# A change to a kernel

A Trainium2 kernel in Tile for eight cores. Each change is traced through the code before it is run; then its result is given, and at the end why.

## The inputs

From the reference program:

~~~python
kernel_name = 'mk_conv_seq_d1_conv_nchw256_40551f'
~~~

The reference program's inputs, by name, type and shape, before any split over the cores:

~~~text
x: bfloat16 [16, 256, 96, 96]
L0_conv_prototypes: bfloat16 [1, 16, 256]
L0_conv_pos_embed: bfloat16 [1, 256, 64, 64]
L0_conv_q_w: bfloat16 [256, 256]
L0_conv_q_b: bfloat16 [256]
L0_conv_k_w: bfloat16 [256, 256]
L0_conv_k_b: bfloat16 [256]
L0_conv_v_w: bfloat16 [256, 256]
L0_conv_v_b: bfloat16 [256]
L0_conv_out_w: bfloat16 [256, 256]
L0_conv_out_b: bfloat16 [256]
L0_conv_dw_w: bfloat16 [256, 1, 3, 3]
L0_conv_bn_g: bfloat16 [256]
L0_conv_bn_b: bfloat16 [256]
L0_conv_bn_mean: bfloat16 [256]
L0_conv_bn_var: bfloat16 [256]
L0_conv_gn_g: bfloat16 [256]
L0_conv_gn_b: bfloat16 [256]
~~~

## The kernel

This version passes the check below.

~~~python
import numpy as np
import ml_dtypes
import concourse.bass as bass
from concourse import mybir
from concourse.expressions_rust import smax, smin
from concourse.libnrt import PhysicalAddress
from concourse.replica_groups import get_dma_mask_from_physical, logical_to_physical_core_id
BF = mybir.dt.bfloat16
F32 = mybir.dt.float32
ACT = mybir.ActivationFunctionType
ALU = mybir.AluOpType
AX = mybir.AxisListType
ET = mybir.EngineType
NCORES = 8
B, C, H, W, P = 16, 256, 96, 96, 16
HW = H * W
NA = 2
SR = H // NCORES
SP_ = SR * W
NS = 4
EPS = 1e-5
SCALE = C ** -0.5
def input_shard_spec():
    return {}
def _consts():
    ident = np.eye(128, dtype=np.float32)
    s0 = np.zeros((128, 98), np.float32)
    s1 = np.zeros((128, 98), np.float32)
    for w in range(96):
        s0[w, w + 1] = 1
        s1[w, w] = 1
    u6 = np.zeros((128, 96), np.float32)
    for w in range(96):
        k, r = divmod(w, 3)
        for j, v in {0: ((2 * k - 1, 1), (2 * k, 5)), 1: ((2 * k, 3), (2 * k + 1, 3)),
                     2: ((2 * k + 1, 5), (2 * k + 2, 1))}[r]:
            u6[min(max(j, 0), 63), w] += v
    e = np.zeros((128, 2, 192), np.float32)
    mo = np.zeros((128, 2), np.float32)
    for j in range(2):
        for r in range(4):
            dy = r - j
            for p in range(P):
                if 0 <= dy <= 2:
                    e[dy * 3 + 0, j, r * 16 + p] = 1
                    e[dy * 3 + 1, j, 64 + r * 16 + p] = 1
                    e[dy * 3 + 2, j, 128 + r * 16 + p] = 1
                if dy == 1:
                    mo[64 + r * 16 + p, j] = 1
    cb = np.concatenate([ident, s0, s1, u6, e.reshape(128, 384)], axis=1).astype(ml_dtypes.bfloat16)
    blk = np.kron(np.eye(4, dtype=np.float32), np.ones((32, 32), np.float32)) / (32.0 * HW)
    cf = np.concatenate([blk, mo], axis=1).astype(np.float32)
    m = np.ones((8, 14), np.float32)
    m[0, 0] = 0
    m[7, 13] = 0
    return cb, cf, m
def kernel(tc, ins, outs):
    nc = tc.nc
    out = outs[0]
    x = ins["x"]
    I = {k[len("L0_conv_"):]: v for k, v in ins.items() if k.startswith("L0_conv_")}
    cbn, cfn, mn = _consts()
    cb_d = nc.inline_tensor(cbn, name="cst_b")
    cf_d = nc.inline_tensor(cfn, name="cst_f")
    m_d = nc.inline_tensor(mn, name="cst_m")
    from contextlib import ExitStack
    with ExitStack() as es:
        sb = es.enter_context(tc.sbuf_pool(name="sb", bufs=1))
        wk = es.enter_context(tc.sbuf_pool(name="wk", bufs=2))
        pcv = es.enter_context(tc.psum_pool(name="pcv", bufs=2))
        py = es.enter_context(tc.psum_pool(name="py", bufs=2))
        pm = es.enter_context(tc.psum_pool(name="pm", bufs=2))
        pid = nc.sync.partition_id()
        slots = [sb.tile([128, HW], BF, name=f"slot{k}") for k in range(NS)]
        xB = [sb.tile([128, 2, HW], BF, name=f"xB{j}") for j in range(2)]
        xA = [sb.tile([128, 2, 14, W], BF, name=f"xA{b}") for b in range(NA)]
        stx = [sb.tile([128, 4], F32, name=f"stx{b}") for b in range(NA)]
        rst = [sb.tile([128, 8, 4], F32, name=f"rst{b}") for b in range(NA)]
        plm = sb.tile([96, SR * 16], BF, name="plm")
        PLB = sb.tile([96, 8, SR * 16], BF, name="PLB")
        cb = sb.tile([128, cbn.shape[1]], BF, name="cb")
        cf = sb.tile([128, cfn.shape[1]], F32, name="cf")
        mA = sb.tile([96, 14], F32, name="mA")
        prot = sb.tile([16, C], BF, name="prot")
        kw = sb.tile([128, 2, C], BF, name="kw")
        qw = sb.tile([128, 2, C + 1], BF, name="qw")
        vw = sb.tile([128, 2, C], BF, name="vw")
        ow = sb.tile([128, 2, C], BF, name="ow")
        dwr = sb.tile([128, 2, 9], BF, name="dwr")
        obr = sb.tile([1, C], BF, name="obr")
        posA = sb.tile([128, 2, 10, 64], BF, name="posA")
        names = ["k_b", "v_b", "bn_g", "bn_b", "bn_mean", "bn_var", "gn_g", "gn_b"]
        vc = sb.tile([128, len(names), 2], BF, name="vc")
        ident, S0, S1, U6 = cb[:, 0:128], cb[0:96, 128:226], cb[0:96, 226:324], cb[0:64, 324:420]
        E = [cb[0:9, 420 + 192 * j:612 + 192 * j] for j in range(2)]
        blk, mo = cf[:, 0:128], [cf[:, 128 + j:129 + j] for j in range(2)]
        xr = x.rearrange("b (h p) r w -> b p h r w", p=128)
        posr = I["pos_embed"].rearrange("o (h p) i j -> (o p) h i j", p=128)
        w2 = lambda n: I[n].rearrange("(h p) e -> p h e", p=128)
        v2 = lambda n: I[n].rearrange("(h p) -> p h", p=128)
        nc.sync.dma_start(out=prot[:], in_=I["prototypes"][0])
        nc.sync.dma_start(out=kw[:], in_=w2("k_w"))
        nc.sync.dma_start(out=qw[:, :, 0:C], in_=w2("q_w"))
        nc.scalar.dma_start(out=cb[:], in_=cb_d[:, :])
        with nc.allow_non_contiguous_dma("vectors"):
            nc.gpsimd.dma_start(out=qw[:, :, C], in_=v2("q_b"))
            for i, n in enumerate(names):
                nc.gpsimd.dma_start(out=vc[:, i, :], in_=v2(n))
            nc.gpsimd.dma_start(out=obr[:], in_=I["out_b"].rearrange("(o c) -> o c", o=1))
            nc.scalar.dma_start(out=dwr[:], in_=I["dw_w"].rearrange("(h p) o a b -> p h (o a b)", p=128))
        def load_strip(b):
            top = smax(pid * SR - 1, 0)
            bot = smin(pid * SR + SR, H - 1)
            nc.sync.dma_start(out=xA[b][:, :, 1:13, :], in_=xr[b][:, :, bass.ds(pid * SR, SR), :])
            nc.sync.dma_start(out=xA[b][:, :, 0:1, :], in_=xr[b][:, :, bass.ds(top, 1), :])
            nc.sync.dma_start(out=xA[b][:, :, 13:14, :], in_=xr[b][:, :, bass.ds(bot, 1), :])
        nc.sync.dma_start(out=posA[:, :, 1:9, :], in_=posr[:, :, bass.ds(pid * 8, 8), :])
        nc.sync.dma_start(out=posA[:, :, 0:1, :], in_=posr[:, :, bass.ds(smax(pid * 8 - 1, 0), 1), :])
        nc.sync.dma_start(out=posA[:, :, 9:10, :], in_=posr[:, :, bass.ds(smin(pid * 8 + 8, 63), 1), :])
        load_strip(0)
        nc.scalar.dma_start(out=vw[:], in_=w2("v_w"))
        nc.scalar.dma_start(out=ow[:], in_=w2("out_w"))
        nc.scalar.dma_start(out=cf[:], in_=cf_d[:, :])
        nc.sync.dma_start(out=mA[:], in_=m_d[bass.ds(pid, 1), :].broadcast_to([96, 14]))
        load_strip(1)
        for j in range(2):
            for hf in range(2):
                eng = nc.gpsimd if j == 0 else nc.vector
                eng.memset(xB[j][:, hf, :].bitcast(F32), 0.0)
        for j in range(2):
            bsrc = xr.rearrange("b p h r w -> b p h (r w)")[bass.ds(smin(pid * 2 + j, B - 1), 1)]
            for q in range(4):
                cs = slice(q * 24 * W, (q + 1) * 24 * W)
                nc.sync.dma_start(out=xB[j][:, :, cs], in_=bsrc[0][:, :, cs] if False else bsrc[:, :, :, cs].rearrange("o p h f -> (o p) h f"),
                                  cond=pid > 0)
        def rsqrt(v, n, tag):
            I32 = mybir.dt.int32
            y = wk.tile([128, n], F32, name="ry" + tag)
            t = wk.tile([128, n], F32, name="rt" + tag)
            nc.vector.tensor_scalar(out=y[:].bitcast(I32), in0=v.bitcast(I32), scalar1=1, scalar2=None, op0=ALU.arith_shift_right)
            nc.vector.tensor_scalar(out=y[:].bitcast(I32), in0=y[:].bitcast(I32), scalar1=-1.0, scalar2=float(0x5F3759DF), op0=ALU.mult, op1=ALU.add)
            for _ in range(3):
                nc.vector.tensor_tensor(out=t[:], in0=y[:], in1=y[:], op=ALU.mult)
                nc.vector.scalar_tensor_tensor(out=t[:], in0=t[:], scalar=-0.5, in1=v, op0=ALU.mult, op1=ALU.mult)
                nc.vector.scalar_tensor_tensor(out=y[:], in0=t[:], scalar=1.5, in1=y[:], op0=ALU.add, op1=ALU.mult)
            return y
        ones = sb.tile([1, 128], BF, name="ones")
        nc.vector.memset(ones[:], 1.0)
        kb_bc = sb.tile([128, 2, 16], BF, name="kb_bc")
        vb_bc = sb.tile([128, 2, 128], BF, name="vb_bc")
        for h in range(2):
            nc.vector.tensor_copy(out=kb_bc[:, h, :], in_=vc[:, 0, h:h + 1].broadcast_to([128, 16]))
            nc.vector.tensor_copy(out=vb_bc[:, h, :], in_=vc[:, 1, h:h + 1].broadcast_to([128, 128]))
        protT = sb.tile([128, 2, 16], BF, name="protT")
        for h in range(2):
            t = pm.tile([128, 16], BF, name="pm")
            nc.tensor.transpose(t[:], prot[:, h * 128:(h + 1) * 128], ident[0:16, 0:16])
            nc.vector.tensor_copy(out=protT[:, h, :], in_=t[:])
        Msb = sb.tile([128, 2, C + 1], BF, name="Msb")
        for h in range(2):
            t = pm.tile([128, C + 1], F32, name="pm")
            for d in range(2):
                nc.tensor.matmul(t[:], lhsT=kw[:, d, h * 128:(h + 1) * 128], rhs=qw[:, d, :], start=d == 0, stop=d == 1)
            nc.vector.tensor_copy(out=Msb[:, h, :], in_=t[:])
        AT = sb.tile([128, 2, 16], BF, name="AT")
        a0 = sb.tile([1, 16], BF, name="a0")
        for h in range(3):
            n, cs = (128, slice(h * 128, (h + 1) * 128)) if h < 2 else (1, slice(C, C + 1))
            t = pm.tile([128, 16], F32, name="pm")
            for d in range(2):
                nc.tensor.matmul(t[0:n, :], lhsT=Msb[:, d, cs], rhs=protT[:, d, :], start=d == 0, stop=False)
            for d in range(2):
                nc.tensor.matmul(t[0:n, :], lhsT=qw[:, d, cs], rhs=kb_bc[:, d, :], start=False, stop=d == 1)
            nc.vector.tensor_scalar(out=AT[:, h, :] if h < 2 else a0[:], in0=t[0:n, :], scalar1=SCALE, scalar2=None, op0=ALU.mult)
        t = pm.tile([64, 10, 16], F32, name="pm")
        for i in range(10):
            for h in range(2):
                nc.tensor.matmul(t[:, i, :], lhsT=posA[:, h, i, :], rhs=AT[:, h, :], start=h == 0, stop=False)
            nc.tensor.matmul(t[:, i, :], lhsT=ones[:, 0:64], rhs=a0[:], start=False, stop=True)
        GA = sb.tile([64, 160], BF, name="GA")
        nc.vector.tensor_copy(out=GA[:], in_=t[:].rearrange("p i q -> p (i q)"))
        t = pm.tile([96, 160], F32, name="pm")
        nc.tensor.matmul(t[:], lhsT=U6, rhs=GA[:], start=True, stop=True)
        t6 = sb.tile([96, 5, 2, 16], F32, name="t6")
        nc.vector.tensor_scalar(out=t6[:].rearrange("p a b q -> p (a b q)"), in0=t[:], scalar1=1.0 / 36, scalar2=None, op0=ALU.mult)
        t3 = sb.tile([96, 4, 16], F32, name="t3")
        nc.vector.tensor_scalar(out=t3[:], in0=t6[:, 1:5, 0, :], scalar1=3.0, scalar2=None, op0=ALU.mult)
        PLA = sb.tile([96, 15, 16], F32, name="PLA")
        plv = PLA[:].rearrange("p (k r) q -> p k r q", r=3)
        nc.vector.scalar_tensor_tensor(out=plv[:, :, 0, :], in0=t6[:, :, 0, :], scalar=5.0, in1=t6[:, :, 1, :], op0=ALU.mult, op1=ALU.add)
        nc.vector.scalar_tensor_tensor(out=plv[:, :, 1, :], in0=t6[:, :, 1, :], scalar=5.0, in1=t6[:, :, 0, :], op0=ALU.mult, op1=ALU.add)
        nc.vector.scalar_tensor_tensor(out=plv[:, 0:4, 2, :], in0=t6[:, 0:4, 1, :], scalar=3.0, in1=t3[:], op0=ALU.mult, op1=ALU.add)
        nc.vector.tensor_copy(out=plm[:], in_=PLA[:, 1:13, :].rearrange("p r q -> p (r q)"))
        owT = sb.tile([128, 2, C], BF, name="owT")
        for d in range(2):
            t = pm.tile([128, 2, 128], BF, name="pm")
            for c in range(2):
                nc.tensor.transpose(t[:, c, :], ow[:, c, d * 128:(d + 1) * 128], ident)
            nc.scalar.copy(out=owT[:, d, :], in_=t[:].rearrange("p c q -> p (c q)"))
        M2 = sb.tile([128, 2, C], BF, name="M2")
        for h in range(2):
            t = pm.tile([128, C], F32, name="pm")
            for d in range(2):
                nc.tensor.matmul(t[:], lhsT=vw[:, d, h * 128:(h + 1) * 128], rhs=owT[:, d, :], start=d == 0, stop=d == 1)
            nc.scalar.copy(out=M2[:, h, :], in_=t[:])
        t = pm.tile([128, C], F32, name="pm")
        protR = sb.tile([128, 2, 8, 16], BF, name="protR")
        for h in range(2):
            nc.vector.tensor_copy(out=protR[:, h], in_=protT[:, h:h + 1, :].broadcast_to([128, 8, 16]))
        for d in range(2):
            nc.tensor.matmul(t[:], lhsT=protR[:, d].rearrange("p a q -> p (a q)"), rhs=M2[:, d, :], start=d == 0, stop=False)
        for d in range(2):
            nc.tensor.matmul(t[:], lhsT=vb_bc[:, d, :], rhs=owT[:, d, :], start=False, stop=False)
        nc.tensor.matmul(t[:], lhsT=ones[:], rhs=obr[:], start=False, stop=True)
        VR = sb.tile([128, C], F32, name="VR")
        nc.vector.tensor_copy(out=VR[:], in_=t[:])
        vf = sb.tile([128, len(names), 2], F32, name="vf")
        nc.vector.tensor_copy(out=vf[:], in_=vc[:])
        inv = sb.tile([128, 2], F32, name="inv")
        beta = sb.tile([128, 2], F32, name="beta")
        nc.vector.tensor_scalar(out=inv[:], in0=vf[:, 5, :], scalar1=EPS, scalar2=None, op0=ALU.add)
        nc.vector.tensor_tensor(out=inv[:], in0=rsqrt(inv[:], 2, "2")[:], in1=vf[:, 2, :], op=ALU.mult)
        nc.vector.tensor_tensor(out=beta[:], in0=inv[:], in1=vf[:, 4, :], op=ALU.mult)
        nc.vector.tensor_tensor(out=beta[:], in0=vf[:, 3, :], in1=beta[:], op=ALU.subtract)
        dws = sb.tile([128, 2, 9], BF, name="dws")
        dwT = sb.tile([9, C], BF, name="dwT")
        for h in range(2):
            nc.vector.tensor_scalar(out=dws[:, h, :], in0=dwr[:, h, :], scalar1=inv[:, h:h + 1], scalar2=None, op0=ALU.mult)
            t = pm.tile([9, 128], BF, name="pm")
            nc.tensor.transpose(t[:], dws[:, h, :], ident)
            nc.vector.tensor_copy(out=dwT[:, h * 128:(h + 1) * 128], in_=t[:])
        W1, W2, WO = [], [], []
        for j in range(2):
            w1 = sb.tile([128, C], BF, name=f"w1_{j}")
            wo2 = sb.tile([128, C], BF, name=f"w2_{j}")
            t = pm.tile([128, 2, C], F32, name="pm")
            nc.tensor.matmul(t[:, 0, :], lhsT=E[j][:, 0:128], rhs=dwT[:], start=True, stop=True)
            nc.tensor.matmul(t[0:64, 1, :], lhsT=E[j][:, 128:192], rhs=dwT[:], start=True, stop=True)
            nc.vector.tensor_tensor(out=w1[:], in0=t[:, 0, :], in1=VR[:], op=ALU.mult)
            nc.vector.tensor_tensor(out=wo2[0:64, :], in0=t[0:64, 1, :], in1=VR[0:64, :], op=ALU.mult)
            nc.vector.tensor_scalar(out=wo2[64:128, :], in0=VR[64:128, :], scalar1=mo[j][64:128, :], scalar2=None, op0=ALU.mult)
            W1.append(w1)
            W2.append(wo2)
        def softmax(xt, rows, pl, attn_out, mask=None):
            n = len(rows)
            lg = pm.tile([96, n, 16], F32, name="pm")
            for r in range(n):
                for h in range(2):
                    nc.tensor.matmul(lg[:, r, :], lhsT=rows[r][h], rhs=AT[:, h, :], start=h == 0, stop=h == 1)
            L = wk.tile([96, 24, 16], F32, name="L")
            s = wk.tile([96, 24], F32, name="s")
            nc.vector.tensor_tensor(out=L[:, 0:n], in0=lg[:], in1=pl, op=ALU.add)
            nc.vector.tensor_reduce(out=s[:, 0:n], in_=L[:, 0:n], axis=AX.X, op=ALU.max)
            nc.vector.tensor_tensor(out=L[:, 0:n], in0=L[:, 0:n], in1=s[:, 0:n].unsqueeze(2).broadcast_to([96, n, 16]), op=ALU.subtract)
            nc.scalar.activation(out=L[:, 0:n], in_=L[:, 0:n], func=ACT.Exp)
            r_ = wk.tile([96, 24], F32, name="rr")
            nc.vector.tensor_reduce(out=r_[:, 0:n], in_=L[:, 0:n], axis=AX.X, op=ALU.add)
            nc.vector.reciprocal(out=r_[:, 0:n], in_=r_[:, 0:n])
            if mask is not None:
                nc.vector.tensor_tensor(out=r_[:, 0:n], in0=r_[:, 0:n], in1=mask, op=ALU.mult)
            nc.vector.tensor_tensor(out=attn_out, in0=L[:, 0:n], in1=r_[:, 0:n].unsqueeze(2).broadcast_to([96, n, 16]), op=ALU.mult)
        def im2col(attn, im, g0, ng):
            t = pm.tile([128, ng, 98], F32, name="pm")
            for g in range(ng):
                a = attn[:, 2 * (g0 + g):2 * (g0 + g) + 4, :].rearrange("p r q -> p (r q)")
                nc.tensor.matmul(t[0:64, g, :], lhsT=a, rhs=S0, start=True, stop=True)
                nc.tensor.matmul(t[64:128, g, :], lhsT=a, rhs=S1, start=True, stop=True)
            nc.scalar.copy(out=im[:, g0:g0 + ng, :], in_=t[:])
        def conv(im, h, xv, g0, ng, sums, si):
            hs = slice(h * 128, (h + 1) * 128)
            n = ng * W
            cv = pcv.tile([128, 2, 512], F32, name="cv")
            yps = []
            for j in range(2):
                yp = py.tile([128, 512], F32, name="yp")
                yps.append(yp)
                i0 = im[:, g0:g0 + ng, 0:96]
                nc.tensor.matmul(cv[:, j, 0:n], lhsT=W1[j][:, hs], rhs=i0, start=True, stop=False)
                nc.tensor.matmul(yp[:, 0:n], lhsT=ident, rhs=xv[:, g0:g0 + ng, j, :], start=True, stop=False)
                nc.tensor.matmul(cv[:, j, 0:n], lhsT=W2[j][0:64, hs], rhs=im[0:64, g0:g0 + ng, 2:98], start=False, stop=True)
                nc.tensor.matmul(yp[:, 0:n], lhsT=W2[j][64:128, hs], rhs=im[64:128, g0:g0 + ng, 0:96], start=False, stop=True)
            g = wk.tile([128, 2, 384], BF, name="g")
            nc.scalar.activation(out=g[:, :, 0:n], in_=cv[:, :, 0:n], func=ACT.Gelu, bias=beta[:, h:h + 1])
            for j in range(2):
                nc.vector.scalar_tensor_tensor(
                    out=xv[:, g0:g0 + ng, j, :], in0=yps[j][:, 0:n].rearrange("p (g w) -> p g w", w=W), scalar=1.0,
                    in1=g[:, j, 0:n].rearrange("p (g w) -> p g w", w=W), op0=ALU.mult, op1=ALU.add,
                    accum_out=sums[:, si + j:si + j + 1])
        def affine(tot, h):
            sc = wk.tile([128, 4], F32, name="sc")
            nc.vector.tensor_copy(out=sc[:, 0:2], in_=tot)
            nc.vector.scalar_tensor_tensor(out=sc[:, 2:3], in0=sc[:, 0:1], scalar=sc[:, 0:1], in1=sc[:, 1:2], op0=ALU.mult, op1=ALU.subtract)
            nc.vector.tensor_scalar(out=sc[:, 2:3], in0=sc[:, 2:3], scalar1=-1.0, scalar2=0.0, op0=ALU.mult, op1=ALU.max)
            nc.vector.tensor_scalar(out=sc[:, 2:3], in0=sc[:, 2:3], scalar1=EPS, scalar2=None, op0=ALU.add)
            nc.vector.tensor_tensor(out=sc[:, 2:3], in0=rsqrt(sc[:, 2:3], 1, "1")[:], in1=vf[:, 6, h:h + 1], op=ALU.mult)
            nc.vector.tensor_tensor(out=sc[:, 3:4], in0=sc[:, 0:1], in1=sc[:, 2:3], op=ALU.mult)
            nc.vector.tensor_tensor(out=sc[:, 3:4], in0=vf[:, 7, h:h + 1], in1=sc[:, 3:4], op=ALU.subtract)
            return sc
        junk = sb.tile([128, 24 * W], BF, name="junk")
        yA = [xA[b][:, :, 1:13, :].rearrange("p h r w -> p h (r w)") for b in range(NA)]
        nsem = NS + 1 + 1 + NA + 7 * 2 * NA
        grp = [list(range(8))]
        with tc.collective(replica_groups=grp, shared_outs=[PLB[:], *(r[:] for r in rst), *(s[:] for s in slots)], sems=nsem) as cc:
            s_pl, s_credit = cc.sems[0], cc.sems[1]
            s_st = cc.sems[2:2 + NA]
            s_slot = cc.sems[2 + NA:2 + NA + NS]
            s_a = cc.sems[2 + NA + NS:]
            inc = cc.remote_dma_broadcast_einops(PLB[:], plm[:], remote_sem=s_pl, repeat="R p f -> S p R f")
            cc.wait_inc(s_pl, inc, acquire=[PLB[:]])
            attnA, imA, sumA = [], [], []
            for b in range(NA):
                at = sb.tile([96, 14, 16], BF, name=f"attnA{b}")
                softmax(xA[b], [[xA[b][:, h, r, :] for h in range(2)] for r in range(14)], PLA[:, 0:14, :], at[:], mask=mA[:])
                attnA.append(at)
            for b in range(NA):
                im = sb.tile([128, 6, 98], BF, name=f"imA{b}")
                im2col(attnA[b], im, 0, 3)
                im2col(attnA[b], im, 3, 3)
                sums = sb.tile([128, 8], F32, name=f"sumA{b}")
                for h in range(2):
                    xv = xA[b][:, h, 1:13, :].rearrange("p (g j) w -> p g j w", j=2)
                    for q in range(2):
                        conv(im, h, xv, 3 * q, 3, sums, h * 4 + q * 2)
                    nc.scalar.activation(out=junk[:, 0:SP_], in_=xA[b][:, h, 1:13, :].rearrange("p r w -> p (r w)"), func=ACT.Square,
                                         accum_out=stx[b][:, 2 * h + 1:2 * h + 2])
                    nc.vector.tensor_reduce(out=stx[b][:, 2 * h:2 * h + 1], in_=sums[:, 4 * h:4 * h + 4], axis=AX.X, op=ALU.add)
            def finish_strip(b):
                tot = wk.tile([128, 4], F32, name="tot")
                nc.vector.tensor_reduce(out=tot[:], in_=rst[b][:].rearrange("p r k -> p k r"), axis=AX.X, op=ALU.add)
                t = pm.tile([128, 4], F32, name="pm")
                nc.tensor.matmul(t[:], lhsT=blk, rhs=tot[:], start=True, stop=True)
                for h in range(2):
                    sc = affine(t[:, 2 * h:2 * h + 2], h)
                    nc.vector.tensor_scalar(out=yA[b][:, h, :], in0=yA[b][:, h, :],
                                            scalar1=sc[:, 2:3], scalar2=sc[:, 3:4], op0=ALU.mult, op1=ALU.add)
            outr = out.rearrange("b (h p) r w -> b h p (r w)", p=128)
            def route(arm, to):
                src = arm.pa.phys
                dst = logical_to_physical_core_id(arm.logical - arm.logical % 8 + to)
                pa = PhysicalAddress.from_phys(dst, node_id=arm.node_id_4)
                return dict(pid=pa.pnc, routing_id=pa.rid), get_dma_mask_from_physical(src % 128, dst)
            def mask_from(arm, frm):
                src = logical_to_physical_core_id(arm.logical - arm.logical % 8 + frm)
                return get_dma_mask_from_physical(src, arm.pa.phys % 128)
            def arm_strip(arm, b):
                rank = arm.logical % 8
                if rank:
                    to, m = route(arm, 0)
                    for h in range(2):
                        cc.remote_dma(slots[(2 * b + h) % NS][:, rank * SP_:(rank + 1) * SP_], yA[b][:, h, :],
                                      remote_sem=s_a[(b * 2 + h) * 7 + rank - 1], dma_engine_mask=m, **to)
                else:
                    for r in range(8):
                        for h in range(2):
                            k = (2 * b + h) % NS
                            cs = slice(r * SP_, (r + 1) * SP_)
                            if r == 0:
                                src = yA[b][:, h, :]
                            else:
                                src = slots[k][:, cs]
                                cc.wait_inc(s_a[(b * 2 + h) * 7 + r - 1], mask_from(arm, r).bit_count(), acquire=[src])
                            nc.sync.dma_start(out=outr[b, h][:, cs], in_=src)
            units = [(j, h, s) for j in range(2) for h in range(2) for s in range(1, 8)]
            def arm_units(arm, us):
                rank = arm.logical % 8
                if rank:
                    to, m = route(arm, 0)
                    for u in us:
                        j, h, s = units[u]
                        if s != rank:
                            continue
                        cc.wait_inc(s_credit, 1, block_collective=True)
                        cc.remote_dma(slots[u % NS][:], xB[j][:, h, :], remote_sem=s_slot[u % NS], dma_engine_mask=m, **to)
                else:
                    for u in us:
                        j, h, s = units[u]
                        to, m = route(arm, s)
                        cc.remote_sem_update(s_credit, dma_engine_mask=m & -m, release=[slots[u % NS][:]], **to)
                        cc.wait_inc(s_slot[u % NS], mask_from(arm, s).bit_count(), acquire=[slots[u % NS][:]])
                        nc.sync.dma_start(out=outr[NA + 2 * (s - 1) + j, h], in_=slots[u % NS][:])
            def stats_send(b):
                inc = cc.remote_dma_broadcast_einops(rst[b][:], stx[b][:], remote_sem=s_st[b], repeat="R p f -> S p R f")
                cc.wait_inc(s_st[b], inc, acquire=[rst[b][:]])
            stats_send(0)
            finish_strip(0)
            for arm in tc.SwitchCoreId([ET.Pool, ET.SP]):
                arm_strip(arm, 0)
            stats_send(1)
            finish_strip(1)
            for j in range(2):
                at = sb.tile([96, 98, 16], BF, name="attnB")
                nc.vector.memset(at[:, 0:1, :], 0.0)
                nc.vector.memset(at[:, 97:98, :], 0.0)
                im = sb.tile([128, 48, 98], BF, name="imB")
                pl = PLB[:].rearrange("p a (r q) -> p (a r) q", q=16)
                for q in range(4):
                    rows = [[xB[j][:, h, r * W:(r + 1) * W] for h in range(2)] for r in range(24 * q, 24 * q + 24)]
                    softmax(xB[j], rows, pl[:, 24 * q:24 * q + 24, :], at[:, 1 + 24 * q:25 + 24 * q, :])
                for g in range(12):
                    im2col(at, im, 4 * g, 4)
                for h in range(2):
                    sums = wk.tile([128, 24], F32, name="sums")
                    sq = wk.tile([128, 4], F32, name="sq")
                    st2 = wk.tile([128, 2], F32, name="st2")
                    xv = xB[j][:, h, :].rearrange("p (g j w) -> p g j w", j=2, w=W)
                    for q in range(4):
                        for g in range(3):
                            conv(im, h, xv, 4 * (3 * q + g), 4, sums, 2 * (3 * q + g))
                        nc.scalar.activation(out=junk[:], in_=xB[j][:, h, q * 24 * W:(q + 1) * 24 * W], func=ACT.Square,
                                             accum_out=sq[:, q:q + 1])
                    nc.vector.tensor_reduce(out=st2[:, 0:1], in_=sums[:], axis=AX.X, op=ALU.add)
                    nc.vector.tensor_reduce(out=st2[:, 1:2], in_=sq[:], axis=AX.X, op=ALU.add)
                    t = pm.tile([128, 2], F32, name="pm")
                    nc.tensor.matmul(t[:], lhsT=blk, rhs=st2[:], start=True, stop=True)
                    sc = affine(t[:], h)
                    nc.vector.tensor_scalar(out=xB[j][:, h, :], in0=xB[j][:, h, :], scalar1=sc[:, 2:3], scalar2=sc[:, 3:4],
                                            op0=ALU.mult, op1=ALU.add)
            for arm in tc.SwitchCoreId([ET.Pool, ET.SP]):
                arm_strip(arm, 1)
                arm_units(arm, range(28))
~~~

## The check

Each version is built for the chip and then run in the instruction-level simulator with its race detector on. The run must end, and the outputs must be finite and agree with the reference within bounds. A version can fail by a data race, a semaphore race, a deadlock, NaN or inf, wrong values, a read of memory that it has not written, or a refusal by the build. The simulator fills memory that was never written with NaN and refuses most reads of bytes that still belong to an earlier tile. Tile gives a tile its slot at its first write; tiles of one tag take their slots in the order in which the code first writes them, while other ready work may be reordered; a deadlock over slots is found when the kernel is built.

## Change 1, to the kernel above

~~~diff
--- before.py
+++ after.py
@@ -17,7 +17,8 @@
 NA = 2
 SR = H // NCORES
 SP_ = SR * W
-NS = 4
+NS = 8
+UQ = HW // 2
 EPS = 1e-5
 SCALE = C ** -0.5
 def input_shard_spec():
@@ -35,7 +36,7 @@
         for j, v in {0: ((2 * k - 1, 1), (2 * k, 5)), 1: ((2 * k, 3), (2 * k + 1, 3)),
                      2: ((2 * k + 1, 5), (2 * k + 2, 1))}[r]:
             u6[min(max(j, 0), 63), w] += v
-    e = np.zeros((128, 2, 192), np.float32)
+    e = np.zeros((128, 2, 256), np.float32)
     mo = np.zeros((128, 2), np.float32)
     for j in range(2):
         for r in range(4):
@@ -47,7 +48,7 @@
                     e[dy * 3 + 2, j, 128 + r * 16 + p] = 1
                 if dy == 1:
                     mo[64 + r * 16 + p, j] = 1
-    cb = np.concatenate([ident, s0, s1, u6, e.reshape(128, 384)], axis=1).astype(ml_dtypes.bfloat16)
+    cb = np.concatenate([ident, s0, s1, u6, e.reshape(128, 512)], axis=1).astype(ml_dtypes.bfloat16)
     blk = np.kron(np.eye(4, dtype=np.float32), np.ones((32, 32), np.float32)) / (32.0 * HW)
     cf = np.concatenate([blk, mo], axis=1).astype(np.float32)
     m = np.ones((8, 14), np.float32)
@@ -71,7 +72,7 @@
         py = es.enter_context(tc.psum_pool(name="py", bufs=2))
         pm = es.enter_context(tc.psum_pool(name="pm", bufs=2))
         pid = nc.sync.partition_id()
-        slots = [sb.tile([128, HW], BF, name=f"slot{k}") for k in range(NS)]
+        slots = [sb.tile([128, UQ], BF, name=f"slot{k}") for k in range(NS)]
         xB = [sb.tile([128, 2, HW], BF, name=f"xB{j}") for j in range(2)]
         xA = [sb.tile([128, 2, 14, W], BF, name=f"xA{b}") for b in range(NA)]
         stx = [sb.tile([128, 4], F32, name=f"stx{b}") for b in range(NA)]
@@ -92,7 +93,7 @@
         names = ["k_b", "v_b", "bn_g", "bn_b", "bn_mean", "bn_var", "gn_g", "gn_b"]
         vc = sb.tile([128, len(names), 2], BF, name="vc")
         ident, S0, S1, U6 = cb[:, 0:128], cb[0:96, 128:226], cb[0:96, 226:324], cb[0:64, 324:420]
-        E = [cb[0:9, 420 + 192 * j:612 + 192 * j] for j in range(2)]
+        E = [cb[0:9, 420 + 256 * j:676 + 256 * j] for j in range(2)]
         blk, mo = cf[:, 0:128], [cf[:, 128 + j:129 + j] for j in range(2)]
         xr = x.rearrange("b (h p) r w -> b p h r w", p=128)
         posr = I["pos_embed"].rearrange("o (h p) i j -> (o p) h i j", p=128)
@@ -114,25 +115,28 @@
             nc.sync.dma_start(out=xA[b][:, :, 1:13, :], in_=xr[b][:, :, bass.ds(pid * SR, SR), :])
             nc.sync.dma_start(out=xA[b][:, :, 0:1, :], in_=xr[b][:, :, bass.ds(top, 1), :])
             nc.sync.dma_start(out=xA[b][:, :, 13:14, :], in_=xr[b][:, :, bass.ds(bot, 1), :])
+        load_strip(0)
         nc.sync.dma_start(out=posA[:, :, 1:9, :], in_=posr[:, :, bass.ds(pid * 8, 8), :])
         nc.sync.dma_start(out=posA[:, :, 0:1, :], in_=posr[:, :, bass.ds(smax(pid * 8 - 1, 0), 1), :])
         nc.sync.dma_start(out=posA[:, :, 9:10, :], in_=posr[:, :, bass.ds(smin(pid * 8 + 8, 63), 1), :])
-        load_strip(0)
         nc.scalar.dma_start(out=vw[:], in_=w2("v_w"))
         nc.scalar.dma_start(out=ow[:], in_=w2("out_w"))
         nc.scalar.dma_start(out=cf[:], in_=cf_d[:, :])
         nc.sync.dma_start(out=mA[:], in_=m_d[bass.ds(pid, 1), :].broadcast_to([96, 14]))
         load_strip(1)
+        zc = sb.tile([128, 1], F32, name="zc")
+        mhalf = sb.tile([128, 2], F32, name="mhalf")
+        nc.vector.memset(mhalf[:], -0.5)
+        nc.vector.memset(zc[:], 0.0)
+        nc.gpsimd.memset(xB[1][:, 0, :].bitcast(F32), 0.0)
+        nc.scalar.copy(out=xB[1][:, 1, :].bitcast(F32), in_=zc[:].broadcast_to([128, HW // 2]))
         for j in range(2):
-            for hf in range(2):
-                eng = nc.gpsimd if j == 0 else nc.vector
-                eng.memset(xB[j][:, hf, :].bitcast(F32), 0.0)
-        for j in range(2):
-            bsrc = xr.rearrange("b p h r w -> b p h (r w)")[bass.ds(smin(pid * 2 + j, B - 1), 1)]
+            bid = pid + NA if j == 0 else smin(pid + (NA + 7), B - 1)
+            bsrc = xr.rearrange("b p h r w -> b p h (r w)")[bass.ds(bid, 1)]
+            kw_ = {} if j == 0 else dict(cond=pid > 0)
             for q in range(4):
                 cs = slice(q * 24 * W, (q + 1) * 24 * W)
-                nc.sync.dma_start(out=xB[j][:, :, cs], in_=bsrc[0][:, :, cs] if False else bsrc[:, :, :, cs].rearrange("o p h f -> (o p) h f"),
-                                  cond=pid > 0)
+                nc.sync.dma_start(out=xB[j][:, :, cs], in_=bsrc[:, :, :, cs].rearrange("o p h f -> (o p) h f"), **kw_)
         def rsqrt(v, n, tag):
             I32 = mybir.dt.int32
             y = wk.tile([128, n], F32, name="ry" + tag)
@@ -232,15 +236,17 @@
         W1, W2, WO = [], [], []
         for j in range(2):
             w1 = sb.tile([128, C], BF, name=f"w1_{j}")
-            wo2 = sb.tile([128, C], BF, name=f"w2_{j}")
+            w2_ = sb.tile([128, C], BF, name=f"w2_{j}")
+            wo = sb.tile([128, C], BF, name=f"wo_{j}")
             t = pm.tile([128, 2, C], F32, name="pm")
             nc.tensor.matmul(t[:, 0, :], lhsT=E[j][:, 0:128], rhs=dwT[:], start=True, stop=True)
-            nc.tensor.matmul(t[0:64, 1, :], lhsT=E[j][:, 128:192], rhs=dwT[:], start=True, stop=True)
+            nc.tensor.matmul(t[:, 1, :], lhsT=E[j][:, 128:256], rhs=dwT[:], start=True, stop=True)
             nc.vector.tensor_tensor(out=w1[:], in0=t[:, 0, :], in1=VR[:], op=ALU.mult)
-            nc.vector.tensor_tensor(out=wo2[0:64, :], in0=t[0:64, 1, :], in1=VR[0:64, :], op=ALU.mult)
-            nc.vector.tensor_scalar(out=wo2[64:128, :], in0=VR[64:128, :], scalar1=mo[j][64:128, :], scalar2=None, op0=ALU.mult)
+            nc.vector.tensor_tensor(out=w2_[:], in0=t[:, 1, :], in1=VR[:], op=ALU.mult)
+            nc.scalar.activation(out=wo[:], in_=VR[:], func=ACT.Copy, scale=mo[j])
             W1.append(w1)
-            W2.append(wo2)
+            W2.append(w2_)
+            WO.append(wo)
         def softmax(xt, rows, pl, attn_out, mask=None):
             n = len(rows)
             lg = pm.tile([96, n, 16], F32, name="pm")
@@ -277,8 +283,8 @@
                 i0 = im[:, g0:g0 + ng, 0:96]
                 nc.tensor.matmul(cv[:, j, 0:n], lhsT=W1[j][:, hs], rhs=i0, start=True, stop=False)
                 nc.tensor.matmul(yp[:, 0:n], lhsT=ident, rhs=xv[:, g0:g0 + ng, j, :], start=True, stop=False)
-                nc.tensor.matmul(cv[:, j, 0:n], lhsT=W2[j][0:64, hs], rhs=im[0:64, g0:g0 + ng, 2:98], start=False, stop=True)
-                nc.tensor.matmul(yp[:, 0:n], lhsT=W2[j][64:128, hs], rhs=im[64:128, g0:g0 + ng, 0:96], start=False, stop=True)
+                nc.tensor.matmul(cv[:, j, 0:n], lhsT=W2[j][:, hs], rhs=im[:, g0:g0 + ng, 2:98], start=False, stop=True)
+                nc.tensor.matmul(yp[:, 0:n], lhsT=WO[j][:, hs], rhs=i0, start=False, stop=True)
             g = wk.tile([128, 2, 384], BF, name="g")
             nc.scalar.activation(out=g[:, :, 0:n], in_=cv[:, :, 0:n], func=ACT.Gelu, bias=beta[:, h:h + 1])
             for j in range(2):
@@ -286,25 +292,32 @@
                     out=xv[:, g0:g0 + ng, j, :], in0=yps[j][:, 0:n].rearrange("p (g w) -> p g w", w=W), scalar=1.0,
                     in1=g[:, j, 0:n].rearrange("p (g w) -> p g w", w=W), op0=ALU.mult, op1=ALU.add,
                     accum_out=sums[:, si + j:si + j + 1])
-        def affine(tot, h):
-            sc = wk.tile([128, 4], F32, name="sc")
-            nc.vector.tensor_copy(out=sc[:, 0:2], in_=tot)
-            nc.vector.scalar_tensor_tensor(out=sc[:, 2:3], in0=sc[:, 0:1], scalar=sc[:, 0:1], in1=sc[:, 1:2], op0=ALU.mult, op1=ALU.subtract)
-            nc.vector.tensor_scalar(out=sc[:, 2:3], in0=sc[:, 2:3], scalar1=-1.0, scalar2=0.0, op0=ALU.mult, op1=ALU.max)
-            nc.vector.tensor_scalar(out=sc[:, 2:3], in0=sc[:, 2:3], scalar1=EPS, scalar2=None, op0=ALU.add)
-            nc.vector.tensor_tensor(out=sc[:, 2:3], in0=rsqrt(sc[:, 2:3], 1, "1")[:], in1=vf[:, 6, h:h + 1], op=ALU.mult)
-            nc.vector.tensor_tensor(out=sc[:, 3:4], in0=sc[:, 0:1], in1=sc[:, 2:3], op=ALU.mult)
-            nc.vector.tensor_tensor(out=sc[:, 3:4], in0=vf[:, 7, h:h + 1], in1=sc[:, 3:4], op=ALU.subtract)
+        def affine(mean, msq, hs, n, pool_pow):
+            sc = wk.tile([128, 4, 2], F32, name="sc")
+            m, v, a, b_ = (sc[:, k, 0:n] for k in range(4))
+            nc.vector.tensor_copy(out=m, in_=mean)
+            nc.vector.tensor_tensor(out=v, in0=m, in1=m, op=ALU.mult)
+            nc.vector.tensor_tensor(out=v, in0=msq, in1=v, op=ALU.subtract)
+            nc.vector.tensor_scalar(out=v, in0=v, scalar1=0.0, scalar2=EPS, op0=ALU.max, op1=ALU.add)
+            if pool_pow:
+                nc.gpsimd.tensor_tensor(out=a, in0=v, in1=mhalf[:, 0:n], op=ALU.pow)
+                r = a
+            else:
+                r = rsqrt(v, n, str(n))[:]
+            nc.vector.tensor_tensor(out=a, in0=r, in1=vf[:, 6, hs], op=ALU.mult)
+            nc.vector.tensor_tensor(out=b_, in0=m, in1=a, op=ALU.mult)
+            nc.vector.tensor_tensor(out=b_, in0=vf[:, 7, hs], in1=b_, op=ALU.subtract)
             return sc
         junk = sb.tile([128, 24 * W], BF, name="junk")
         yA = [xA[b][:, :, 1:13, :].rearrange("p h r w -> p h (r w)") for b in range(NA)]
-        nsem = NS + 1 + 1 + NA + 7 * 2 * NA
+        nsem = 1 + NA + 2 * NS + 7 * 2 * NA
         grp = [list(range(8))]
         with tc.collective(replica_groups=grp, shared_outs=[PLB[:], *(r[:] for r in rst), *(s[:] for s in slots)], sems=nsem) as cc:
-            s_pl, s_credit = cc.sems[0], cc.sems[1]
-            s_st = cc.sems[2:2 + NA]
-            s_slot = cc.sems[2 + NA:2 + NA + NS]
-            s_a = cc.sems[2 + NA + NS:]
+            s_pl = cc.sems[0]
+            s_st = cc.sems[1:1 + NA]
+            s_slot = cc.sems[1 + NA:1 + NA + NS]
+            s_credit = cc.sems[1 + NA + NS:1 + NA + 2 * NS]
+            s_a = cc.sems[1 + NA + 2 * NS:]
             inc = cc.remote_dma_broadcast_einops(PLB[:], plm[:], remote_sem=s_pl, repeat="R p f -> S p R f")
             cc.wait_inc(s_pl, inc, acquire=[PLB[:]])
             attnA, imA, sumA = [], [], []
@@ -329,10 +342,11 @@
                 nc.vector.tensor_reduce(out=tot[:], in_=rst[b][:].rearrange("p r k -> p k r"), axis=AX.X, op=ALU.add)
                 t = pm.tile([128, 4], F32, name="pm")
                 nc.tensor.matmul(t[:], lhsT=blk, rhs=tot[:], start=True, stop=True)
+                tv = t[:].rearrange("p (h k) -> p h k", k=2)
+                sc = affine(tv[:, :, 0], tv[:, :, 1], slice(0, 2), 2, True)
                 for h in range(2):
-                    sc = affine(t[:, 2 * h:2 * h + 2], h)
                     nc.vector.tensor_scalar(out=yA[b][:, h, :], in0=yA[b][:, h, :],
-                                            scalar1=sc[:, 2:3], scalar2=sc[:, 3:4], op0=ALU.mult, op1=ALU.add)
+                                            scalar1=sc[:, 2, h:h + 1], scalar2=sc[:, 3, h:h + 1], op0=ALU.mult, op1=ALU.add)
             outr = out.rearrange("b (h p) r w -> b h p (r w)", p=128)
             def route(arm, to):
                 src = arm.pa.phys
@@ -342,42 +356,48 @@
             def mask_from(arm, frm):
                 src = logical_to_physical_core_id(arm.logical - arm.logical % 8 + frm)
                 return get_dma_mask_from_physical(src, arm.pa.phys % 128)
+            def landing(b, h, r):
+                return slots[(2 * b + h) * 2 + r // 4][:, (r % 4) * SP_:(r % 4 + 1) * SP_]
             def arm_strip(arm, b):
                 rank = arm.logical % 8
                 if rank:
                     to, m = route(arm, 0)
                     for h in range(2):
-                        cc.remote_dma(slots[(2 * b + h) % NS][:, rank * SP_:(rank + 1) * SP_], yA[b][:, h, :],
+                        cc.remote_dma(landing(b, h, rank), yA[b][:, h, :],
                                       remote_sem=s_a[(b * 2 + h) * 7 + rank - 1], dma_engine_mask=m, **to)
                 else:
-                    for r in range(8):
-                        for h in range(2):
-                            k = (2 * b + h) % NS
-                            cs = slice(r * SP_, (r + 1) * SP_)
+                    for h in range(2):
+                        for r in range(8):
                             if r == 0:
                                 src = yA[b][:, h, :]
                             else:
-                                src = slots[k][:, cs]
+                                src = landing(b, h, r)
                                 cc.wait_inc(s_a[(b * 2 + h) * 7 + r - 1], mask_from(arm, r).bit_count(), acquire=[src])
-                            nc.sync.dma_start(out=outr[b, h][:, cs], in_=src)
-            units = [(j, h, s) for j in range(2) for h in range(2) for s in range(1, 8)]
-            def arm_units(arm, us):
+                            nc.sync.dma_start(out=outr[b, h][:, r * SP_:(r + 1) * SP_], in_=src)
+            units = [(0, h, s, q) for h in range(2) for s in (0, 1, 4, 2, 6, 3, 5, 7) for q in range(2)]
+            units += [(1, h, s, q) for h in range(2) for s in (1, 4, 2, 6, 3, 5) for q in range(2)]
+            remote = [u for u in units if u[2]]
+            def arm_units(arm):
                 rank = arm.logical % 8
                 if rank:
                     to, m = route(arm, 0)
-                    for u in us:
-                        j, h, s = units[u]
+                    for v, (j, h, s, q) in enumerate(remote):
                         if s != rank:
                             continue
-                        cc.wait_inc(s_credit, 1, block_collective=True)
-                        cc.remote_dma(slots[u % NS][:], xB[j][:, h, :], remote_sem=s_slot[u % NS], dma_engine_mask=m, **to)
+                        cc.wait_inc(s_credit[v % NS], 1, block_collective=True)
+                        cc.remote_dma(slots[v % NS][:], xB[j][:, h, q * UQ:(q + 1) * UQ], remote_sem=s_slot[v % NS], dma_engine_mask=m, **to)
                 else:
-                    for u in us:
-                        j, h, s = units[u]
-                        to, m = route(arm, s)
-                        cc.remote_sem_update(s_credit, dma_engine_mask=m & -m, release=[slots[u % NS][:]], **to)
-                        cc.wait_inc(s_slot[u % NS], mask_from(arm, s).bit_count(), acquire=[slots[u % NS][:]])
-                        nc.sync.dma_start(out=outr[NA + 2 * (s - 1) + j, h], in_=slots[u % NS][:])
+                    v = 0
+                    for j, h, s, q in units:
+                        src = xB[j][:, h, q * UQ:(q + 1) * UQ]
+                        if s:
+                            to, m = route(arm, s)
+                            src = slots[v % NS][:]
+                            cc.remote_sem_update(s_credit[v % NS], dma_engine_mask=m & -m, release=[src], **to)
+                            cc.wait_inc(s_slot[v % NS], mask_from(arm, s).bit_count(), acquire=[src])
+                            v += 1
+                        bid = s + (NA if j == 0 else NA + 7)
+                        nc.sync.dma_start(out=outr[bid, h][:, q * UQ:(q + 1) * UQ], in_=src)
             def stats_send(b):
                 inc = cc.remote_dma_broadcast_einops(rst[b][:], stx[b][:], remote_sem=s_st[b], repeat="R p f -> S p R f")
                 cc.wait_inc(s_st[b], inc, acquire=[rst[b][:]])
@@ -412,9 +432,11 @@
                     nc.vector.tensor_reduce(out=st2[:, 1:2], in_=sq[:], axis=AX.X, op=ALU.add)
                     t = pm.tile([128, 2], F32, name="pm")
                     nc.tensor.matmul(t[:], lhsT=blk, rhs=st2[:], start=True, stop=True)
-                    sc = affine(t[:], h)
-                    nc.vector.tensor_scalar(out=xB[j][:, h, :], in0=xB[j][:, h, :], scalar1=sc[:, 2:3], scalar2=sc[:, 3:4],
-                                            op0=ALU.mult, op1=ALU.add)
+                    sc = affine(t[:, 0:1], t[:, 1:2], slice(h, h + 1), 1, False)
+                    for q in range(2):
+                        cs = slice(q * UQ, (q + 1) * UQ)
+                        nc.vector.tensor_scalar(out=xB[j][:, h, cs], in0=xB[j][:, h, cs], scalar1=sc[:, 2, 0:1], scalar2=sc[:, 3, 0:1],
+                                                op0=ALU.mult, op1=ALU.add)
             for arm in tc.SwitchCoreId([ET.Pool, ET.SP]):
                 arm_strip(arm, 1)
-                arm_units(arm, range(28))
+                arm_units(arm)
~~~

### Trace

1. The diff, hunk by hunk.
 - `NS = 8`, `UQ = HW // 2` = 4608.
 - `e` grows to (128, 2, 256), `cb` to 932 columns, `E` slices move.
 - `slots` become eight [128, 4608] BF tiles.
 - `load_strip(0)` moves before the `posA` loads.
 - New `zc`, `mhalf`; only `xB[1]` is zeroed; `xB[0]` loads unconditionally, with a new batch mapping.
 - `W2` becomes full height; `WO` is new; the second matmul of each pair in `conv` takes 128 rows.
 - `affine` is rewritten, with a GpSimd `pow` for the strips.
 - Semaphores: `nsem` = 1+2+16+28 = 47, credits per slot.
 - `landing`, `arm_strip`, `units`, `arm_units` are new or rewritten; the last normalisation is split in two.

2. Constants. 128+98+98+96 = 420, plus 512 = 932. `E[0]` is 420:676, `E[1]` is 676:932. Columns 0..63, 64..127 and 128..191 hold the three dx taps, and 192..255 are zero. The slices end exactly at the table end.

3. Convolution. `t[:, 1, :]` is now written on all 128 partitions by `E[j][:, 128:256]`, rows 64..127 as zeros. `w2_` is therefore zero there. Are the `im` rows 64..127 read at `2:98` defined? `im2col` writes `t[64:128, g, :]` over all 98 columns through S1, and the copy moves the whole tile, so zero times finite is zero. Rows 0..63 at column c+2 hold attention at c+1, the dx=2 tap, as needed.
 `wo` is `VR` scaled by `mo[j]`, which is 1 only on the dy=1 rows of 64..127. With `rhs=i0` those rows give the unshifted attention, equal to the old half-height product. The per-partition scale is a [128,1] fp32 SBUF operand, which the Trainium skill's ScalarE page lists among ACTIVATE's inputs.
 The tile `t` is 2×256×4 = 2048 B, one bank. Its two `start=True` matmuls both finish a group, and clearing bits leaves the first half's data in place. Nothing accumulates later.

4. Input mapping. j=0: `bid = pid + 2`, so batches 2..9, within bounds for pid 0..7. j=1: `smin(pid + 9, 15)` with `pid > 0`, so pids 1..6 get 10..15 and pid 7 repeats 15. On core 0 the `xB[1]` load is skipped. Is it then unwritten? GpSimd zeroes half 0 as [128, 4608] F32, and `nc.scalar.copy` zeroes half 1 from `zc`, whose memset is emitted before. 4608×4 = 18432 B = 9216 BF elements. Both halves are covered. `xB[0]` needs no zeroing, as all cores load four quarters of 2304 columns over both halves.

5. Output coverage. Strips write batches 0 and 1. Units with j=0 write `s + 2` for s = 0..7, i.e. 2..9; j=1 writes `s + 9` for s = 1..6, i.e. 10..15. Each has h = 0,1 and q = 0,1. All 16 batches appear once; pid 7's duplicate is never sent. Core 0's own `xB[0]` goes out directly, as s=0.

6. `affine`. For strips, `tv[:, :, 0]` and `tv[:, :, 1]` are [128,2] means and mean squares, matching `stx` order 2h, 2h+1. `v = msq - m*m` has one PSUM input; the other is SBUF `sc`. The clamp at 0 and `+ EPS` keep the base positive, so power -0.5 is finite. The GpSimd operands `a`, `v`, `mhalf` all lie in SBUF, and `mhalf` is set to -0.5 over two columns. Whether GpSimd accepts `ALU.pow` in a two-tensor op is a question the Trainium skill does not say; no printed line refuses it, so it remains a small risk.
 For whole images n=1: `t[:, 0:1]`, `t[:, 1:2]`, and `rsqrt(v, 1, "1")` keeps its old tags. `sc[:, 2, 0:1]` and `sc[:, 3, 0:1]` are scale and shift. In `finish_strip`, `h:h + 1` selects the right column. On core 0's zero image the clamp and EPS keep the root finite.

7. Strip landing. `SP_` = 1152, and four strips fill 4608. b=0 uses slots 0,1 (h=0) and 2,3 (h=1); b=1 uses 4..7. Rank 7, b=1, h=1 lands in slot 7, columns 3456:4608, inside the tile. Core 0 reads the same expression after `wait_inc` on index `(b*2+h)*7 + r - 1`, 0..27, matching the sender. Exchanging the r and h loops at the root changes only the order of its waits; each sender issues h=0 then h=1 and waits on nothing from the root there.

8. Unit trips. `remote` holds 28+24 = 52 entries, numbered identically on both sides because the root increments `v` only for nonzero `s`.
 First: v=0, rank 1, slot 0, `s_credit[0]`. Middle: v=28, rank 1, j=1, slot 4. Last: v=51, rank 5, slot 3. The root's `src` is the same slot.
 Does slot 0's first credit race strip 0? `release=[src]` names the whole slot, and `arm_strip(arm, 0)` reads it earlier. Slots 4..7 are likewise read by `arm_strip(arm, 1)` before their first credits.

9. Can two increments satisfy one wait? Slot 0 is used at v = 0, 8, 16, 24, 32, 40, 48. The credit for v=8 releases slot 0 after the output DMA of v=0, which itself follows the wait on `s_slot[0]`. So rank 3's data increment comes after that wait.
 On rank 1, `s_credit[0]` rises for v=0 and v=40. The second follows the slot-0 chain, which starts with data rank 1 sent only after its first credit wait. Credits for v=0 and v=1 sit on different semaphores, so their arrival order cannot be confused.

10. Can the credits form a cycle? Each sender blocks on its own entries in increasing `v`; the root issues credits in that same order, and each waits only for the unit eight earlier. Senders need no later root action to produce `xB`, and the s=0 DMAs send core 0's own `xB[0]`, with no credit. The new `pow` waits for stats that every core sends before its own `finish_strip`. No cycle.

11. Space, in 32-byte-padded bytes per partition.
 - slots 73728 + xB 73728 + xA 10752 = 158208.
 - Tiles from `stx` to `vc`: 64+256+384+3072+1888+544+64+512+1024+1056+2048+64+512+2560+32 = 14080, giving 172288.
 - `zc`, `mhalf`, `ones`, biases, `protT`: 64+256+64+512+64 = 960, giving 173248.
 - `Msb` through `PLA`: 1056+64+32+320+640+256+960 = 3328, giving 176576.
 - `owT` through `dwT`: 1024+1024+512+1024+128+64+512 = 4288, giving 180864.
 - Six weights 3072, `junk` 4608, attnA 896, imA 2368, sumA 64, attnB 3136, imB 9408: 204416.
 - `wk`: 2×(128+1536+96+96+1536+32+32+96+32+32) = 7232, giving 211648.
 The skill's SBUF page gives 224 − 16, about 208 KiB. That leaves about 1,200 bytes, so the total fits, narrowly. Any hidden builder reserve is not printed.

12. Weighing. Mapping, shapes, landing slots and credits all agree. The riskiest access is the reuse of strip landing slots by unit transfers, closed by `release=[src]` on the whole slot before each credit. Residual doubts are the narrow space and the GpSimd `pow`; both would end in a build refusal. The forecast is a pass.

Verdict before the run: it passes the check (chance of passing: 77 in 100).

### Result

The version passed the check.

## Why change 1 passed

A near version failed with a semaphore race:

~~~text
concourse.bass_interp.WorkerRaceCondition: Worker process crashed during simulation: 5 (exit code 1)
Worker 5 raised bass_rust.SemaphoreRace: Pool (I-37223) waits for semaphore $102 collective_1_88 >= 1, which can be met by core 0 (I-5131) (incremented it to 1) and also by core 0 (I-5134) (incremented it to 2): on hardware the wait may pass after either.
~~~

From that version to this one:

~~~diff
--- before.py
+++ after.py
@@ -311,11 +311,12 @@
         junk = sb.tile([128, 24 * W], BF, name="junk")
         yA = [xA[b][:, :, 1:13, :].rearrange("p h r w -> p h (r w)") for b in range(NA)]
-        nsem = NS + 1 + 1 + NA + 7 * 2 * NA
+        nsem = 1 + NA + 2 * NS + 7 * 2 * NA
         grp = [list(range(8))]
         with tc.collective(replica_groups=grp, shared_outs=[PLB[:], *(r[:] for r in rst), *(s[:] for s in slots)], sems=nsem) as cc:
-            s_pl, s_credit = cc.sems[0], cc.sems[1]
-            s_st = cc.sems[2:2 + NA]
-            s_slot = cc.sems[2 + NA:2 + NA + NS]
-            s_a = cc.sems[2 + NA + NS:]
+            s_pl = cc.sems[0]
+            s_st = cc.sems[1:1 + NA]
+            s_slot = cc.sems[1 + NA:1 + NA + NS]
+            s_credit = cc.sems[1 + NA + NS:1 + NA + 2 * NS]
+            s_a = cc.sems[1 + NA + 2 * NS:]
             inc = cc.remote_dma_broadcast_einops(PLB[:], plm[:], remote_sem=s_pl, repeat="R p f -> S p R f")
             cc.wait_inc(s_pl, inc, acquire=[PLB[:]])
@@ -384,5 +385,5 @@
                         if s != rank:
                             continue
-                        cc.wait_inc(s_credit, 1, block_collective=True)
+                        cc.wait_inc(s_credit[v % NS], 1, block_collective=True)
                         cc.remote_dma(slots[v % NS][:], xB[j][:, h, q * UQ:(q + 1) * UQ], remote_sem=s_slot[v % NS], dma_engine_mask=m, **to)
                 else:
@@ -393,5 +394,5 @@
                             to, m = route(arm, s)
                             src = slots[v % NS][:]
-                            cc.remote_sem_update(s_credit, dma_engine_mask=m & -m, release=[src], **to)
+                            cc.remote_sem_update(s_credit[v % NS], dma_engine_mask=m & -m, release=[src], **to)
                             cc.wait_inc(s_slot[v % NS], mask_from(arm, s).bit_count(), acquire=[src])
                             v += 1
~~~

The riskiest place is a sender's credit. `units` now holds both `q` halves of a rank side by side, so core 0 issues two credits to one rank in a row. The `cc.wait_inc` on `s_slot[v % NS]` between them does not hold the second one: without `block_collective=True` it runs no wait itself; core 0's later accesses to the buffer in `acquire=`, here the output DMA among them, wait for the count, and the second credit names another slot. Only a release could hold the second credit back: rank 5 has v=10 and v=11. The release for v=11 concerns slot 3, last used by rank 4's v=3, so it follows neither rank 5's first credit wait nor the arrival of that first credit.

The near version put both on one `s_credit`; its message has a Pool wait for >= 1 that core 0's first or second increment can meet. Its counts of 1 and 2 are the first two credits that core sent there; worker 5 is rank 4, so they are v=2 and v=3. `s_credit[v % NS]` gives them semaphores 2 and 3, and rank 5's v=10 and v=11 too.

Rank 5 meets semaphore 2 again at v=50. That credit follows the slot-2 chain 10, 18, 26, 34, 42: each `release=[src]` waits for the earlier output DMA, which waits for that unit's data, and rank 5 sends v=10 only after its blocking wait.

One `s_credit` was safe in the starting kernel: a rank's units lay 7 apart with 4 slots. Before u=7's credit, Pool issued u=4's, whose release of slot 0 needed rank 1's data for u=0.

The rule comes from the message: a wait meant for one increment must not also be satisfiable by a second one that nothing orders after the wait or after the increment it counts.

The trace in hindsight. The forecast was right. Step 9 decided it: "Credits for v=0 and v=1 sit on different semaphores", with the reuse at v=40 ordered through slot 0. Step 10 is false where it says each credit "waits only for the unit eight earlier": v=0 to 7 have no such unit, and their releases wait for the strip reads of the landing slots, as step 8 noted. The absence of a cycle stands. Step 7 says too much with "changes only the order of its waits": exchanging the loops also changes the order of the root's output DMAs, which write disjoint slices, so no harm follows. Step 11's sum recounts to 211648 bytes, about 1,200 below the limit of about 208 KiB. The pass settles its doubt over a builder reserve and step 6's over `ALU.pow` on GpSimd, for the build and the simulator; on a chip both are not run.

To carry over. When a change splits a transfer so that one core gets two credits in a row, check whether the second credit's release depends on that core's first wait or on the first credit's arrival; if it depends on neither, the two credits must not share a semaphore on which each is waited for with a count of 1, and separate semaphores, as here, cure it.
